# A change to a kernel

A Trainium2 kernel in raw Bass. Each change is traced through the code before it is run; then its result is given, and at the end why.

## The inputs

From the reference program:

~~~python
kernel_name = 'mk_hybrid_d1_jaxref_r8_09f96b'
~~~

The reference program's inputs, by name, type and shape:

~~~text
L0_attn_a_x: float32 [4, 256, 256]
L0_attn_a_w_dq: float32 [192, 256]
L0_attn_a_w_uq: float32 [256, 192]
L0_attn_a_w_dkv: float32 [64, 256]
L0_attn_a_w_uk: float32 [256, 64]
L0_attn_a_w_uv: float32 [256, 64]
L0_attn_a_w_qr: float32 [1024, 192]
L0_attn_a_w_kr: float32 [1024, 256]
L0_attn_a_w_out: float32 [256, 256]
L0_attn_b_Wq: float32 [256, 256]
L0_attn_b_Wk: float32 [256, 64]
L0_attn_b_Wv: float32 [256, 64]
L0_attn_b_Wo: float32 [256, 256]
L0_ffn_router_w: float32 [8, 256]
L0_ffn_Wg: float32 [8, 688, 256]
L0_ffn_Wu: float32 [8, 688, 256]
L0_ffn_Wd: float32 [8, 256, 688]
~~~

## The kernel

This version passes the check below. Parts that the changes do not touch are left out, as marked.

~~~python
import math
from contextlib import ExitStack
import numpy as np
import concourse.bass as bass
from concourse import mybir
F32 = mybir.dt.float32
BF16 = mybir.dt.bfloat16
U16 = mybir.dt.uint16
I32 = mybir.dt.int32
U32 = mybir.dt.uint32
ALU = mybir.AluOpType
ACT = mybir.ActivationFunctionType
AX = mybir.AxisListType.X
P = 128
B, S, D = 4, 256, 256
T = B * S
NT = T // P
KD = D // P
EPS = 1e-5
HA, HDA, RD, CQ, CKV = 16, 16, 64, 192, 64
HB, HDB, KVB = 32, 8, 8
GA, GB = HA // 4, HB // 4
SCALE_A = 1.0 / math.sqrt(HDA + RD)
SCALE_B = 1.0 / math.sqrt(HDB)
CQH = CQ // 2
RA = 96
PARTS = 3
RB = PARTS * PARTS * HDB
RBZ = 96
NEG = -1e30
E, I, TOPK = 8, 688, 2
IH = I // 2
GU = 2 * I
CH = [115, 115, 115, 115, 114, 114]
CO = [0, 115, 230, 345, 460, 574]
ROUTED = T * TOPK
SLOTS_T = (ROUTED - E) // P + E
# ... lines 38 to 52 left out
    masks = np.stack([np.concatenate([none, diag], 1), np.concatenate([diag.T, none], 1)], 1)
    sel = np.arange(PARTS * 32)[:, None] % 32 == np.arange(32)[None, :]
# ... lines 55 to 66 left out
def build_hybrid(nc, dr, out):
    ctx = ExitStack()
    with ctx:
# ... lines 70 to 73 left out
        wgu = sb("wgu", [P, E * KD * GU], F32)
        R1 = sb("R1", [P, E * 6 * D], F32)
        R2 = sb("R2", [P, 6144], F32)
        xres = sb("xres", [P, NT, D], F32)
        XN = sb("XN", [P, NT * D], F32)
        xnT = sb("xnT", [P, KD, T], F32)
        PTR = sb("PTR", [P, 2 * 3 * 512], F32)
        wqb = sb("wqb", [P, KD, D], F32)
        wkvb = sb("wkvb", [P, KD, 2 * KVB * HDB], F32)
        wob = sb("wob", [P, KD, D], F32)
        vaug = sb("vaug", [P, 2 * HA * 32], F32)
        rope = sb("rope", [P, 2, S], F32)
        ident = sb("ident_sb", [P, P], F32)
        identb = sb("identb_sb", [P, P], BF16)
        masks = sb("masks_sb", [P, 2, 2 * P], BF16)
        sel = sb("sel_sb", [PARTS * 32, 32], BF16)
        xn = XN[:, :].rearrange("p (t d) -> p t d", t=NT)
        wd = R1[0:CH[0], :]
        def room(o, n):
            return wgu[:, o:o + n]
# ... lines 94 to 105 left out
        vaug2 = room(o, 2 * HA * 32); o += 2 * HA * 32
# ... lines 107 to 117 left out
        PT = PTR[:, :].rearrange("p (n b s) -> p n b s", n=2, b=3)
        oun = XN[:, 0:512].rearrange("p (n s) -> p n s", n=2)
        otok = XN[:, 512:1024].rearrange("p (q d) -> p q d", q=2)
        oT = XN[:, 1024:1536].rearrange("p (k s) -> p k s", k=2)
        nmax = XN[:, 1536:1600].rearrange("p (q h) -> p q h", q=2)
        nrem = XN[:, 1600:1664].rearrange("p (q h) -> p q h", q=2)
# ... lines 124 to 130 stand in the diff
        var = stat[:, 64:72]
# ... lines 132 to 162 left out
        onesb = R2[:, o:o + 64].bitcast(BF16); o += 64
# ... lines 164 to 171 stand in the diff
        rem = XN[:, 0:512].rearrange("p (a s) -> p a s", a=2)
        qparts = XN[:, 512:2048].bitcast(BF16).rearrange("p (m n a s) -> p m n a s", m=2, n=PARTS, a=2)
        ropek = R2[:, 5632:6144].rearrange("p (c s) -> p c s", c=2)
        BK = [ctx.enter_context(nc.psum_tensor(f"bank{i}", [P, 512], F32)) for i in range(8)]
        xs_d = nc.dram_tensor("slots_in", [SLOTS, D], F32, kind="Internal").ap()
        ys_d = nc.dram_tensor("slots_out", [SLOTS, D], F32, kind="Internal").ap()
        q_d = nc.dram_tensor("q_parts", [B, PARTS * HDB, HB, S], BF16, kind="Internal").ap()
        k_d = nc.dram_tensor("k_parts", [B, PARTS * HDB, KVB, S], BF16, kind="Internal").ap()
# ... lines 180 to 183 left out
        s_wgu = sem("s_wgu")
# ... lines 185 to 191 left out
        AN = ("placed values scores maxima hi rest mid lo max_t max_e shifted exps pv pv_e out_t recips "
              "divided all_t all_e projected added")
        AT = {0: named("at0", AN), 2: named("at2", AN)}
        PA = named("pa", "item evac_s evac_v summed placed_k")
        PB = named("pb", "placed_2 item prod summed hi rest mid lo stored_k stored0 stored1 zeroed vall")
        FN = ("own consts logits count rank1 "
              "slot eid dlt exp1 scatter xs0 xs1 x_t x_e gu silu hid hid_t hte_v hte_s "
              "down y_e ys0 ys1 g0 g1 g2 g3 added")
        FF = {1: named("ff1", FN), 3: named("ff3", FN)}
        def later(eng, sem, count):
            if not (isinstance(count, int) and count == 0):
                eng.wait_ge(sem, count)
# ... lines 204 to 234 left out
        def norm_tensor(l):
            s = LN[l]
            for t in range(NT):
                nc.tensor.wait_ge(s["normed"], t + 1)
                if t >= 4:
                    nc.tensor.wait_ge(s["evac_v" if t % 2 else "evac_s"], (t - 4) // 2 + 1)
                for k in range(KD):
                    last = nc.tensor.transpose(BK[t % 4][:, k * P:(k + 1) * P], xn[:, t, k * P:(k + 1) * P], ident[:, :])
                last.then_inc(s["transposed"], 1)
        def wait_normed(eng, l):
            eng.wait_ge(LN[l]["evac_s"], NT // 2)
            eng.wait_ge(LN[l]["evac_v"], NT // 2)
# ... lines 247 to 374 stand in the diff
                                            start=kk == 0, stop=kk == KD - 1)
            last.then_inc(s["projected"], 1)
# ... lines 377 to 403 stand in the diff
            nc.vector.wait_ge(s["rest"], b + 1)
# ... lines 405 to 447 stand in the diff
        ROT = [2, 3, 4, 5, 9, 10, 11, 12]
        PLACED_A = 16 * (2 * 8 + 8)
        PLACED_K = 16 * 8
        def wait_item(eng, b, i):
            if i in BY_V:
# ... lines 453 to 464 left out
                    nc.tensor.wait_ge(AT[0]["maxima"], b * 3 * GA)
# ... lines 466 to 492 left out
                    nc.vector.tensor_copy(ckvT[:, :], bk[0:CKV, 0:S]).then_inc(PA["evac_v"], 1)
# ... lines 494 to 526 left out
                nc.gpsimd.tensor_tensor(dst[:, 1, :], t[:, 0, 1, :], t[:, 1, 0, :], ALU.add).then_inc(PA["summed"], 1)
# ... lines 528 to 542 left out
        PLACED_B = 16 * (PARTS + PARTS * PARTS)
        def project_b_tensor():
            s = PB
            for i in range(B + 1):
                bk = BK[i % 2]
                if i >= 2:
                    nc.tensor.wait_ge(s["prod"], i - 1)
                for a in range(2):
# ... lines 551 to 554 left out
                    else:
                        for b in range(B):
                            for kk in range(KD):
                                last = nc.tensor.matmul(bk[32 * b:32 * b + 32, a * S:(a + 1) * S],
                                                        wkvb[:, kk, a * 32:(a + 1) * 32], xnT[:, kk, b * S:(b + 1) * S],
                                                        start=kk == 0, stop=kk == KD - 1,
                                                        tile_position=(0, 32 * b), skip_group_check=True)
                last.then_inc(s["item"], 1)
            for t in range(NT):
                for kk in range(KD):
                    last = nc.tensor.matmul(BK[2][:, t * 64:(t + 1) * 64], xnT[:, kk, t * P:(t + 1) * P],
                                            wkvb[:, kk, 64:128], start=kk == 0, stop=kk == KD - 1)
# ... lines 567 to 573 stand in the diff
                nc.vector.wait_ge(s["summed"], i + 1)
                if i == 2:
                    nc.vector.wait_ge(s["stored_k"], 16 * B)
                elif i > 2:
                    nc.vector.wait_ge(s[f"stored{i % 2}"], 16)
# ... lines 579 to 599 left out
        def project_b_gpsimd():
            s = PB
            for i in range(B + 1):
                m = i % 2
                nc.gpsimd.wait_ge(s["prod"], i + 1)
                if i >= 2:
# ... lines 606 to 620 stand in the diff
                nc.scalar.wait_ge(PB["lo"], i + 1)
                for b in range(B) if i == 0 else [i - 1]:
                    if i == 0:
                        dst, src, stored = k_d[b], qparts[32 * b:32 * b + 32, 0, :, :, :], PB["stored_k"]
                    else:
                        dst, src, stored = q_d[b], qparts[:, i % 2, :, :, :], PB[f"stored{i % 2}"]
# ... lines 627 to 649 stand in the diff
                for kk in range(KD):
                    last = nc.tensor.matmul(BK[7][:, t * E:(t + 1) * E], xnT[:, kk, t * P:(t + 1) * P], rw[:, kk, :],
                                            start=kk == 0, stop=kk == KD - 1)
            last.then_inc(s["logits"], 1)
# ... lines 654 to 794 left out
        def tile_vector(l, i, n, p):
            s = FF[l]
            v = nc.vector
            for half in range(2):
                v.wait_ge(s["silu"], 2 * i + half + 1)
                v.wait_ge(s["gu"], 4 * i + 2 * half + 2)
                later(v, s["hid_t"], 2 * i)
                v.tensor_tensor(hh[:, half * IH:(half + 1) * IH], sg[:, half * IH:(half + 1) * IH],
                                BK[2 * half + 1][:, 0:IH], ALU.mult).then_inc(s["hid"], 1)
            v.wait_ge(s["hid_t"], 2 * i + 1)
            v.tensor_copy(hT[:, p, 0:4, :], BK[4][0:CH[0], :].rearrange("p (c s) -> p c s", c=4)).then_inc(s["hte_v"], 1)
# ... lines 806 to 812 stand in the diff
                if nxt:
                    tile_transpose(l, i + 1, n + p, 1 - p)
                tile_up(l, i, n, p, e)
                tile_down(l, i - 1, n + p - 1, 1 - p, before)
# ... lines 817 to 879 left out
        def combine_vector(l):
            s = FF[l]
            for t in range(NT):
                nc.vector.wait_ge(s[f"g{t % 4}"], 32 * (t // 4 + 1))
                nc.vector.scalar_tensor_tensor(out=xres[:, t, :], in0=yg[:, t % 4, 0, :], scalar=w01[:, 0, t:t + 1],
                                               in1=xres[:, t, :], op0=ALU.mult, op1=ALU.add).then_inc(s["own"], 1)
                owned[l] += 1
# ... lines 887 to 892 stand in the diff
            for dst, src in ((tri.bitcast(U16), "tri"), (onesb.bitcast(U16), "onesb"), (small, "small"), (rw, "rw")):
                nc.sync.dma_start(dst, dr[src]).then_inc(s["consts"], 16)
# ... lines 895 to 897 left out
        def _(sp):
# ... lines 899 to 901 left out
            for dst, src in ((ident[:, :], "ident"), (identb[:, :].bitcast(U16), "identb"), (masks[:, :, :].bitcast(U16), "masks"),
                             (sel[:, :].bitcast(U16), "sel"), (rope[:, :, :], "rope_a")):
                sp.dma_start(dst, dr[src]).then_inc(s_const, 16)
            for dst, src in ((wdq, "wdq"), (wdkv, "wdkv"), (wkr, "wkr"), (wuq, "wuq"), (wuk, "wuk"), (wuv, "wuv"),
                             (wqr, "wqr"), (woa, "woa")):
# ... lines 907 to 914 stand in the diff
            for b in range(B):
                place_a_sync(b)
            sp.wait_ge(AT[0]["shifted"], (B - 1) * 3 * GA)
            sp.wait_ge(PA["placed_k"], B * PLACED_K)
            sp.wait_ge(AT[0]["placed"], B * PLACED_A)
            wdv = R1[:, :].rearrange("p (e m) -> p e m", e=E)
            for e in range(E):
                sp.dma_start(wdv[0:CH[0], e, 0:4 * D], dr["wd4"][e]).then_inc(s_wd, 16)
                sp.dma_start(wdv[0:CH[5], e, 4 * D:6 * D], dr["wd2"][e]).then_inc(s_wd, 16)
            sp.wait_ge(AT[0]["pv"], (B - 1) * GA)
# ... lines 925 to 932 stand in the diff
            sp.dma_start(rope[:, :, :], dr["rope_b"]).then_inc(s_const, 16)
# ... lines 934 to 943 stand in the diff
            for t in range(NT):
                sp.wait_ge(FF[3]["added"], t + 1)
                sp.dma_start(od[:, t, :], xres[:, t, :]).then_inc(s_out, 16)
            sp.wait_ge(s_out, 16 * NT)
# ... lines 948 to 968 left out
        def _(dve):
# ... lines 970 to 972 left out
# ... lines 973 to 996 stand in the diff
            combine_vector(3)
        @block.scalar
        def _(act):
# ... lines 1000 to 1004 left out
            for b in range(B):
                if b > 0:
# ... lines 1007 to 1013 stand in the diff
            experts_scalar(1)
# ... lines 1015 to 1027 stand in the diff
        @block.tensor
        def _(pe):
# ... lines 1030 to 1032 left out
            pe.wait_ge(s_wa, 16 * 8)
# ... lines 1034 to 1047 stand in the diff
            route_tensor(1)
            experts_tensor(1)
            norm_tensor(2)
# ... lines 1051 to 1064 stand in the diff
            route_tensor(3)
# ... lines 1066 to 1095 left out
    dr = {n: nc.dram_tensor(f"in_{n}", v.shape, mybir.dt.from_np(v.dtype), kind="ExternalInput").ap()
          for n, v in arrays.items()}
# ... lines 1098 to 1101 left out
~~~

## The check

Each version is built for the chip and then run in the instruction-level simulator with its race detector on. The run must end, and the outputs must be finite and agree with the reference within bounds. A version can fail by a data race, a semaphore race, a deadlock, NaN or inf, wrong values, a read of memory that it has not written, or a refusal by the build. The simulator fills memory that was never written with NaN and refuses most reads of bytes that still belong to an earlier tile.

## Change 1, to the kernel above

~~~diff
--- before.py
+++ after.py
@@ -124,7 +124,7 @@
         rec = XN[:, 1664:1672].rearrange("p (q j) -> p q j", q=2)
         nparts = XN[:, 1672:1768].bitcast(BF16).rearrange("p (q n h) -> p q n h", q=2, n=PARTS)
         npartf = XN[:, 1672:1768].bitcast(BF16).rearrange("p (q m) -> p q m", q=2)
-        nT = XN[0:PARTS * 32, 1768:1896].bitcast(BF16)
+        nTs = [XN[0:PARTS * 32, c:c + 128].bitcast(BF16) for c in (1768, 1896)]
         stat = sb("stat", [P, 112], F32)
         bst = stat[:, 0:NT * 6].rearrange("p (t n) -> p t n", t=NT)
         mv = stat[:, 48:48 + NT * 2].rearrange("p (t n) -> p t n", t=NT)
@@ -164,8 +164,9 @@
         small = R2[:, o:o + 160]; o += 160
         assert o <= 6144, o
         yg = PTR[:, 0:2048].rearrange("p (n k d) -> p n k d", n=4, k=2)
-        qsb = R2[0:RBZ, 0:HB * S // 2].bitcast(BF16).rearrange("p (h s) -> p h s", h=HB)
-        ksb = R2[0:RBZ, 4096:4096 + KVB * S // 2].bitcast(BF16).rearrange("p (h s) -> p h s", h=KVB)
+        heads_b = [room(6 * KD * GU, (HB + KVB) * S // 2), R2[:, 0:(HB + KVB) * S // 2]]
+        qsb = [st[0:RBZ, 0:HB * S // 2].bitcast(BF16).rearrange("p (h s) -> p h s", h=HB) for st in heads_b]
+        ksb = [st[0:RBZ, HB * S // 2:].bitcast(BF16).rearrange("p (h s) -> p h s", h=KVB) for st in heads_b]
         vall = R2[:, 5120:5120 + NT * 64].rearrange("p (t n) -> p t n", t=NT)
         rtb = PTR[:, 0:2048].rearrange("p (m c a s) -> p m c a s", m=2, c=2, a=2)
         rsb = PTR[:, 2048:3072].rearrange("p (m a s) -> p m a s", m=2, a=2)
@@ -247,128 +248,148 @@
         def heads(l, b=0):
             if l == 0:
                 return GA, (lambda h: qst[b % 2][:, h, :]), (lambda h: kst[b % 2][:, h, :]), (lambda h: h), HDA, SCALE_A, woa
-            return GB, (lambda h: qsb[:, h, :]), (lambda h: ksb[:, h // 4, :]), (lambda h: h // 4), HDB, SCALE_B, wob
-        def scores_tensor(l, b, groups):
+            return (GB, (lambda h: qsb[b % 2][:, h, :]), (lambda h: ksb[b % 2][:, h // 4, :]), (lambda h: h // 4), HDB,
+                    SCALE_B, wob)
+        def values_of(l, b):
+            n = HA if l == 0 else KVB
+            return (vaug2 if l == 0 and b % 2 == 0 else vaug)[:, 0:2 * n * 32].rearrange("p (n h c) -> p n h c", n=2, c=32)
+        def banks(l, g, shifted):
+            first = 3 * (g % 2) if l == 0 else 0 if shifted else 3
+            return BK[first:first + 3]
+        def scores_tensor(l, b, g):
             s = AT[l]
             G, q, k, v, hd, scale, wo = heads(l, b)
-            for g in groups:
-                if g == 0 and l == 0:
-                    if b == 0:
-                        nc.tensor.wait_ge(PA["evac_v"], 2 * len(BY_V))
-                        nc.tensor.wait_ge(PA["evac_s"], 2 * len(BY_S))
-                    nc.tensor.wait_ge(PA["placed_k"], b * PLACED_K + PLACED_K)
-                    nc.tensor.wait_ge(s["placed"], b * PLACED_A + PLACED_A)
-                if g == 0 and l == 2:
-                    if isinstance(b, int) and b == 0:
-                        nc.tensor.wait_ge(PB["vall"], 1)
-                        nc.tensor.wait_ge(PB["prod"], B + 1)
-                    nc.tensor.wait_ge(s["placed"], b * PLACED_B + PLACED_B)
-                if g == G // 2 and l == 2:
-                    nc.tensor.wait_ge(PB["placed_2"], b * PLACED_B + PLACED_B)
-                bank = BK[3 * (g % 2):3 * (g % 2) + 3]
-                if g >= 2:
+            bank = banks(l, g, False)
+            if g == 0 and l == 0:
+                if b == 0:
+                    nc.tensor.wait_ge(PA["evac_v"], 2 * len(BY_V))
+                    nc.tensor.wait_ge(PA["evac_s"], 2 * len(BY_S))
+                nc.tensor.wait_ge(PA["placed_k"], b * PLACED_K + PLACED_K)
+                nc.tensor.wait_ge(s["placed"], b * PLACED_A + PLACED_A)
+            if g == 0 and l == 2:
+                if b == 0:
+                    nc.tensor.wait_ge(PB["vall"], 1)
+                    nc.tensor.wait_ge(PB["prod"], B + 1)
+                nc.tensor.wait_ge(s["placed"], b * PLACED_B + PLACED_B)
+            if g == G // 2 and l == 2:
+                nc.tensor.wait_ge(PB["placed_2"], b * PLACED_B + PLACED_B)
+            def free(i):
+                if l == 2:
+                    later(nc.tensor, s["maxima"], max(3 * (b * G + g - 1) + i + 1, 0))
+                    if i == 2 and g == 0:
+                        later(nc.tensor, s["max_e"], b)
+                elif i == 0 and g >= 2:
                     nc.tensor.wait_ge(s["maxima"], b * 3 * G + 3 * (g - 1))
-                nc.tensor.matmul(bank[0][:, :].rearrange("p (n s) -> p n s", n=4), identb[:, :],
-                                 masks[:, 0, None, P:2 * P].broadcast_to([P, 4, P]),
+            free(0)
+            nc.tensor.matmul(bank[0][:, :].rearrange("p (n s) -> p n s", n=4), identb[:, :],
+                             masks[:, 0, None, P:2 * P].broadcast_to([P, 4, P]),
+                             start=True, stop=False, skip_group_check=True)
+            for j in range(4):
+                h = 4 * g + j
+                last = nc.tensor.matmul(bank[0][:, j * P:(j + 1) * P], q(h)[:, 0:P], k(h)[:, 0:P],
+                                        start=False, stop=j == 3, skip_group_check=True)
+            last.then_inc(s["scores"], 1)
+            for i in range(2):
+                free(1 + i)
+                nc.tensor.matmul(bank[1 + i][:, :].rearrange("p (n s) -> p n s", n=2)[:, :, P:S], identb[:, :],
+                                 masks[:, 0, None, P:2 * P].broadcast_to([P, 2, P]),
                                  start=True, stop=False, skip_group_check=True)
-                for j in range(4):
-                    h = 4 * g + j
-                    last = nc.tensor.matmul(bank[0][:, j * P:(j + 1) * P], q(h)[:, 0:P], k(h)[:, 0:P],
-                                            start=False, stop=j == 3, skip_group_check=True)
+                for j in range(2):
+                    h = 4 * g + 2 * i + j
+                    last = nc.tensor.matmul(bank[1 + i][:, j * S:(j + 1) * S], q(h)[:, P:S], k(h)[:, :],
+                                            start=False, stop=j == 1, skip_group_check=True)
                 last.then_inc(s["scores"], 1)
-                for i in range(2):
-                    nc.tensor.matmul(bank[1 + i][:, :].rearrange("p (n s) -> p n s", n=2)[:, :, P:S], identb[:, :],
-                                     masks[:, 0, None, P:2 * P].broadcast_to([P, 2, P]),
-                                     start=True, stop=False, skip_group_check=True)
-                    for j in range(2):
-                        h = 4 * g + 2 * i + j
-                        last = nc.tensor.matmul(bank[1 + i][:, j * S:(j + 1) * S], q(h)[:, P:S], k(h)[:, :],
-                                                start=False, stop=j == 1, skip_group_check=True)
-                    last.then_inc(s["scores"], 1)
-        def attend_tensor(l, b):
-            s = AT[l]
-            G, q, k, v, hd, scale, wo = heads(l, b)
-            va = (vaug2 if l == 0 and b % 2 == 0 else vaug)[:, 0:2 * v(4 * G - 1) * 32 + 64].rearrange(
-                "p (n h c) -> p n h c", n=2, c=32)
+        def max_tensor(l, b):
+            s = AT[l]
             nc.tensor.wait_ge(s["lo"], b + 1)
-            later(nc.tensor, s["all_e"], b)
+            if l == 0:
+                later(nc.tensor, s["all_e"], b)
             for t in range(2):
-                last = nc.tensor.transpose(BK[7][0:PARTS * 32, :].bitcast(BF16)[:, t * P:(t + 1) * P],
+                last = nc.tensor.transpose(BK[5 if l else 7][0:PARTS * 32, :].bitcast(BF16)[:, t * P:(t + 1) * P],
                                            npartf[:, t, :], identb[:, :])
             last.then_inc(s["max_t"], 1)
-            nc.tensor.wait_ge(s["max_e"], b + 1)
-            if l == 0 and 0 < b < B - 1:
-                nc.tensor.wait_ge(PA["evac_v"], (b + 2) * len(BY_V))
-                nc.tensor.wait_ge(PA["evac_s"], (b + 2) * len(BY_S))
-            def pv(g):
-                n = g % 2
-                nc.tensor.wait_ge(s["exps"], b * 3 * G + 3 * (g + 1))
-                if g == 0:
-                    later(nc.tensor, s["added"], b)
-                    if l == 0:
-                        nc.tensor.wait_ge(PA["evac_s"], (b + 1) * len(BY_S))
-                    else:
-                        nc.tensor.wait_ge(s["values"], b + 1)
-                else:
-                    nc.tensor.wait_ge(s["pv_e"], b * G + g)
-                for j in range(4):
-                    nc.tensor.matmul(BK[6][32 * j:32 * j + 32, 0:S], va[:, 0, v(4 * g + j), :],
-                                     PT[:, n, j // 2, (j % 2) * S:(j % 2 + 1) * S],
-                                     start=True, stop=False, skip_group_check=True, tile_position=(0, 32 * j))
-                for j in range(4):
-                    last = nc.tensor.matmul(BK[6][32 * j:32 * j + 32, P:S], va[:, 1, v(4 * g + j), :],
-                                            PT[:, n, 2, j * P:(j + 1) * P],
-                                            start=False, stop=True, skip_group_check=True, tile_position=(0, 32 * j))
-                last.then_inc(s["pv"], 1)
-            def out_t(g):
-                nc.tensor.wait_ge(s["pv_e"], b * G + g + 1)
-                if g >= 1:
-                    nc.tensor.wait_ge(s["divided"], b * G + g)
-                for t in range(2):
-                    last = nc.tensor.transpose(BK[7][:, t * P:(t + 1) * P], oun[:, g % 2, t * P:(t + 1) * P], ident[:, :])
-                last.then_inc(s["out_t"], 1)
-            for g in range(G + 2):
-                if g < G:
-                    bank = BK[3 * (g % 2):3 * (g % 2) + 3]
-                    if g < 2:
-                        nc.tensor.wait_ge(s["maxima"], (b + 1) * 3 * G)
-                    else:
-                        nc.tensor.wait_ge(s["exps"], b * 3 * G + 3 * (g - 1))
-                    for i in range(2):
-                        nc.tensor.matmul(bank[i][:, :].rearrange("p (n s) -> p n s", n=2)[:, :, 0:P], identb[:, :],
-                                         masks[:, 1, None, 0:P].broadcast_to([P, 2, P]),
-                                         start=True, stop=False, skip_group_check=True)
-                        for j in range(2):
-                            h = 4 * g + 2 * i + j
-                            nc.tensor.matmul(bank[i][:, j * S:(j + 1) * S], sel[:, h:h + 1].broadcast_to([PARTS * 32, P]),
-                                             nT[:, :], start=False, stop=False, skip_group_check=True)
-                            last = nc.tensor.matmul(bank[i][:, j * S:(j + 1) * S], k(h)[:, 0:P], q(h)[:, :],
-                                                    start=False, stop=j == 1, skip_group_check=True)
-                        last.then_inc(s["shifted"], 1)
-                    nc.tensor.matmul(bank[2][:, :].rearrange("p (n s) -> p n s", n=4), identb[:, :],
-                                     masks[:, 1, None, 0:P].broadcast_to([P, 4, P]),
-                                     start=True, stop=False, skip_group_check=True)
-                    for j in range(4):
-                        h = 4 * g + j
-                        nc.tensor.matmul(bank[2][:, j * P:(j + 1) * P], sel[:, h:h + 1].broadcast_to([PARTS * 32, P]),
-                                         nT[:, P:S], start=False, stop=False, skip_group_check=True)
-                        last = nc.tensor.matmul(bank[2][:, j * P:(j + 1) * P], k(h)[:, P:S], q(h)[:, P:S],
-                                                start=False, stop=j == 3, skip_group_check=True)
-                    last.then_inc(s["shifted"], 1)
-                if 1 <= g <= G:
-                    pv(g - 1)
-                if g >= 2:
-                    out_t(g - 2)
-        def out_tensor(l, b):
-            s = AT[l]
-            G, q, k, v, hd, scale, wo = heads(l)
+        def shifted_tensor(l, b, g):
+            s = AT[l]
+            G, q, k, v, hd, scale, wo = heads(l, b)
+            bank, nT = banks(l, g, True), nTs[b % 2]
+            if g == 0:
+                nc.tensor.wait_ge(s["max_e"], b + 1)
+            def free(i):
+                if l == 2:
+                    later(nc.tensor, s["exps"], max(3 * (b * G + g - 1) + i + 1, 0))
+                elif i == 0 and g < 2:
+                    nc.tensor.wait_ge(s["maxima"], (b + 1) * 3 * G)
+                elif i == 0:
+                    nc.tensor.wait_ge(s["exps"], b * 3 * G + 3 * (g - 1))
+            for i in range(2):
+                free(i)
+                nc.tensor.matmul(bank[i][:, :].rearrange("p (n s) -> p n s", n=2)[:, :, 0:P], identb[:, :],
+                                 masks[:, 1, None, 0:P].broadcast_to([P, 2, P]),
+                                 start=True, stop=False, skip_group_check=True)
+                for j in range(2):
+                    h = 4 * g + 2 * i + j
+                    nc.tensor.matmul(bank[i][:, j * S:(j + 1) * S], sel[:, h:h + 1].broadcast_to([PARTS * 32, P]),
+                                     nT[:, :], start=False, stop=False, skip_group_check=True)
+                    last = nc.tensor.matmul(bank[i][:, j * S:(j + 1) * S], k(h)[:, 0:P], q(h)[:, :],
+                                            start=False, stop=j == 1, skip_group_check=True)
+                last.then_inc(s["shifted"], 1)
+            free(2)
+            nc.tensor.matmul(bank[2][:, :].rearrange("p (n s) -> p n s", n=4), identb[:, :],
+                             masks[:, 1, None, 0:P].broadcast_to([P, 4, P]),
+                             start=True, stop=False, skip_group_check=True)
+            for j in range(4):
+                h = 4 * g + j
+                nc.tensor.matmul(bank[2][:, j * P:(j + 1) * P], sel[:, h:h + 1].broadcast_to([PARTS * 32, P]),
+                                 nT[:, P:S], start=False, stop=False, skip_group_check=True)
+                last = nc.tensor.matmul(bank[2][:, j * P:(j + 1) * P], k(h)[:, P:S], q(h)[:, P:S],
+                                        start=False, stop=j == 3, skip_group_check=True)
+            last.then_inc(s["shifted"], 1)
+        def pv_tensor(l, b, g):
+            s = AT[l]
+            G, q, k, v, hd, scale, wo = heads(l, b)
+            va, n = values_of(l, b), g % 2
+            nc.tensor.wait_ge(s["exps"], b * 3 * G + 3 * (g + 1))
+            later(nc.tensor, s["pv_e"], b * G + g)
+            if g == (2 if l else 0):
+                later(nc.tensor, s["added"], b)
+            if g == 0 and l == 0:
+                nc.tensor.wait_ge(PA["evac_s"], (b + 1) * len(BY_S))
+            elif g == 0:
+                nc.tensor.wait_ge(s["values"], b + 1)
+            for j in range(4):
+                nc.tensor.matmul(BK[6][32 * j:32 * j + 32, 0:S], va[:, 0, v(4 * g + j), :],
+                                 PT[:, n, j // 2, (j % 2) * S:(j % 2 + 1) * S],
+                                 start=True, stop=False, skip_group_check=True, tile_position=(0, 32 * j))
+            for j in range(4):
+                last = nc.tensor.matmul(BK[6][32 * j:32 * j + 32, P:S], va[:, 1, v(4 * g + j), :],
+                                        PT[:, n, 2, j * P:(j + 1) * P],
+                                        start=False, stop=True, skip_group_check=True, tile_position=(0, 32 * j))
+            last.then_inc(s["pv"], 1)
+        def out_t_tensor(l, b, g):
+            s = AT[l]
+            G = heads(l)[0]
+            nc.tensor.wait_ge(s["pv_e"], b * G + g + 1)
+            later(nc.tensor, s["divided"], b * G + g)
+            if g == 0:
+                later(nc.tensor, s["all_e"], b)
+            for t in range(2):
+                last = nc.tensor.transpose(BK[7][:, t * P:(t + 1) * P], oun[:, g % 2, t * P:(t + 1) * P], ident[:, :])
+            last.then_inc(s["out_t"], 1)
+        def all_t_tensor(l, b):
+            s = AT[l]
+            G = heads(l)[0]
             nc.tensor.wait_ge(s["divided"], b * G + G)
             for kk in range(KD):
                 for t in range(2):
                     last = nc.tensor.transpose(BK[7][:, (2 * kk + t) * P:(2 * kk + t + 1) * P],
                                                otok[:, t, kk * P:(kk + 1) * P], ident[:, :])
             last.then_inc(s["all_t"], 1)
+        def project_tensor(l, b):
+            s = AT[l]
+            G, wo = heads(l)[0], heads(l)[6]
             nc.tensor.wait_ge(s["all_e"], b + 1)
+            if l == 2 and b < B - 1:
+                nc.tensor.wait_ge(s["pv_e"], (b + 1) * G + 2)
             for t in range(2):
                 for kk in range(KD):
                     last = nc.tensor.matmul(BK[6][:, t * D:(t + 1) * D], oT[:, kk, t * P:(t + 1) * P], wo[:, kk, :],
@@ -377,27 +398,26 @@
         def add_vector(l, b):
             s = AT[l]
             nc.vector.wait_ge(s["projected"], b + 1)
-            xb = xres[:, bass.ds(2 * b, 2), :]
+            xb = xres[:, 2 * b:2 * b + 2, :]
             nc.vector.tensor_tensor(xb, xb, BK[6][:, :].rearrange("p (q d) -> p q d", q=2), ALU.add).then_inc(s["added"], 1)
-        def maxima_vector(l, b, before):
-            s = AT[l]
-            G, q, k, v, hd, scale, wo = heads(l)
+        def maxima_vector(l, b, g):
+            s = AT[l]
+            G = heads(l)[0]
+            bank = banks(l, g, False)
+            nc.vector.wait_ge(s["scores"], b * 3 * G + 3 * g + 1)
+            nc.vector.tensor_reduce(nmax[:, 0, 4 * g:4 * g + 4], bank[0][:, :].rearrange("p (n s) -> p n s", n=4),
+                                    AX, ALU.max, negate=True).then_inc(s["maxima"], 1)
+            for i in range(2):
+                nc.vector.wait_ge(s["scores"], b * 3 * G + 3 * g + 2 + i)
+                nc.vector.tensor_reduce(nmax[:, 1, 4 * g + 2 * i:4 * g + 2 * i + 2],
+                                        bank[1 + i][:, :].rearrange("p (n s) -> p n s", n=2),
+                                        AX, ALU.max, negate=True).then_inc(s["maxima"], 1)
+        def parts_vector(l, b):
+            s = AT[l]
+            G = heads(l)[0]
             nh = 4 * G
-            for g in range(G):
-                bank = BK[3 * (g % 2):3 * (g % 2) + 3]
-                nc.vector.wait_ge(s["scores"], b * 3 * G + 3 * g + 1)
-                if g == 0:
-                    later(nc.vector, s["max_t"], b)
-                nc.vector.tensor_reduce(nmax[:, 0, 4 * g:4 * g + 4], bank[0][:, :].rearrange("p (n s) -> p n s", n=4),
-                                        AX, ALU.max, negate=True).then_inc(s["maxima"], 1)
-                for i in range(2):
-                    nc.vector.wait_ge(s["scores"], b * 3 * G + 3 * g + 2 + i)
-                    nc.vector.tensor_reduce(nmax[:, 1, 4 * g + 2 * i:4 * g + 2 * i + 2],
-                                            bank[1 + i][:, :].rearrange("p (n s) -> p n s", n=2),
-                                            AX, ALU.max, negate=True).then_inc(s["maxima"], 1)
-                if g == 3 and before:
-                    add_vector(l, b - 1)
             nc.vector.wait_ge(s["maxima"], (b + 1) * 3 * G)
+            later(nc.vector, s["max_t"], b)
             nc.vector.tensor_copy(nparts[:, :, 0, 0:nh], nmax[:, :, 0:nh]).then_inc(s["hi"], 1)
             nc.vector.wait_ge(s["hi"], b + 1)
             nc.vector.tensor_tensor(nrem[:, :, 0:nh], nmax[:, :, 0:nh], nparts[:, :, 0, 0:nh], ALU.subtract).then_inc(s["rest"], 1)
@@ -405,43 +425,131 @@
             nc.vector.tensor_copy(nparts[:, :, 1, 0:nh], nrem[:, :, 0:nh]).then_inc(s["mid"], 1)
             nc.vector.wait_ge(s["mid"], b + 1)
             nc.vector.tensor_tensor(nparts[:, :, 2, 0:nh], nrem[:, :, 0:nh], nparts[:, :, 1, 0:nh], ALU.subtract).then_inc(s["lo"], 1)
-        def attend_vector(l, b):
-            s = AT[l]
-            G, q, k, v, hd, scale, wo = heads(l)
-            def divide(g):
-                tt = BK[7][:, 0:S].rearrange("p (q j c) -> p q j c", q=2, c=32)
-                nc.vector.wait_ge(s["out_t"], b * G + g + 1)
-                nc.vector.reciprocal(rec[:, :, :], tt[:, :, :, hd]).then_inc(s["recips"], 1)
-                nc.vector.wait_ge(s["recips"], b * G + g + 1)
-                if g == 0:
-                    later(nc.vector, s["all_t"], b)
-                nc.vector.tensor_tensor(otok[:, :, 4 * g * hd:4 * (g + 1) * hd].rearrange("p q (j c) -> p q j c", j=4),
-                                        tt[:, :, :, 0:hd], rec[:, :, :, None].broadcast_to([P, 2, 4, hd]),
-                                        ALU.mult).then_inc(s["divided"], 1)
-            for g in range(G):
-                nc.vector.wait_ge(s["pv"], b * G + g + 1)
-                if g >= 2:
-                    nc.vector.wait_ge(s["out_t"], b * G + g - 1)
-                nc.vector.tensor_copy(oun[:, g % 2, :], BK[6][:, 0:S]).then_inc(s["pv_e"], 1)
-                if g >= 1:
-                    divide(g - 1)
-            divide(G - 1)
-        def attend_scalar(l, b):
-            s = AT[l]
-            G, q, k, v, hd, scale, wo = heads(l)
+        def pv_vector(l, b, g):
+            s = AT[l]
+            n = b * heads(l)[0] + g
+            nc.vector.wait_ge(s["pv"], n + 1)
+            later(nc.vector, s["out_t"], max(n - 1, 0))
+            nc.vector.tensor_copy(oun[:, g % 2, :], BK[6][:, 0:S]).then_inc(s["pv_e"], 1)
+        def divide_vector(l, b, g):
+            s = AT[l]
+            G, hd = heads(l)[0], heads(l)[4]
+            tt = BK[7][:, 0:S].rearrange("p (q j c) -> p q j c", q=2, c=32)
+            nc.vector.wait_ge(s["out_t"], b * G + g + 1)
+            nc.vector.reciprocal(rec[:, :, :], tt[:, :, :, hd]).then_inc(s["recips"], 1)
+            nc.vector.wait_ge(s["recips"], b * G + g + 1)
+            if g == 0:
+                later(nc.vector, s["all_t"], b)
+            nc.vector.tensor_tensor(otok[:, :, 4 * g * hd:4 * (g + 1) * hd].rearrange("p q (j c) -> p q j c", j=4),
+                                    tt[:, :, :, 0:hd], rec[:, :, :, None].broadcast_to([P, 2, 4, hd]),
+                                    ALU.mult).then_inc(s["divided"], 1)
+        def max_scalar(l, b):
+            s = AT[l]
             nc.scalar.wait_ge(s["max_t"], b + 1)
-            nc.scalar.activation(nT[:, :], BK[7][0:PARTS * 32, :].bitcast(BF16)[:, 0:S], ACT.Copy).then_inc(s["max_e"], 1)
-            for g in range(G):
-                bank = BK[3 * (g % 2):3 * (g % 2) + 3]
-                for i in range(3):
-                    nc.scalar.wait_ge(s["shifted"], b * 3 * G + 3 * g + i + 1)
-                    if i == 0:
-                        later(nc.scalar, s["pv"], b * G + max(g - 1, 0))
-                    nc.scalar.activation(PT[:, g % 2, i, :], bank[i][:, :], ACT.Exp, scale=scale).then_inc(s["exps"], 1)
+            nc.scalar.activation(nTs[b % 2][:, :], BK[5 if l else 7][0:PARTS * 32, :].bitcast(BF16)[:, 0:S],
+                                 ACT.Copy).then_inc(s["max_e"], 1)
+        def exps_scalar(l, b, g):
+            s = AT[l]
+            G, scale = heads(l)[0], heads(l)[5]
+            n = b * G + g
+            for i in range(3):
+                nc.scalar.wait_ge(s["shifted"], 3 * n + i + 1)
+                if i == 0:
+                    later(nc.scalar, s["pv"], max(n - 1, 0))
+                nc.scalar.activation(PT[:, g % 2, i, :], banks(l, g, True)[i][:, :], ACT.Exp, scale=scale).then_inc(s["exps"], 1)
         def out_scalar(l, b):
             s = AT[l]
             nc.scalar.wait_ge(s["all_t"], b + 1)
             nc.scalar.activation(oT[:, :, :], BK[7][:, :].rearrange("p (k s) -> p k s", k=KD), ACT.Copy).then_inc(s["all_e"], 1)
+        def attend_a_tensor(b):
+            max_tensor(0, b)
+            nc.tensor.wait_ge(AT[0]["max_e"], b + 1)
+            if 0 < b < B - 1:
+                nc.tensor.wait_ge(PA["evac_v"], (b + 2) * len(BY_V))
+                nc.tensor.wait_ge(PA["evac_s"], (b + 2) * len(BY_S))
+            for g in range(GA + 2):
+                if g < GA:
+                    shifted_tensor(0, b, g)
+                if 1 <= g <= GA:
+                    pv_tensor(0, b, g - 1)
+                if g >= 2:
+                    out_t_tensor(0, b, g - 2)
+        def maxima_a_vector(b):
+            for g in range(GA):
+                maxima_vector(0, b, g)
+                if g == 3 and b > 0:
+                    add_vector(0, b - 1)
+            parts_vector(0, b)
+        def attend_a_vector(b):
+            for g in range(GA):
+                pv_vector(0, b, g)
+                if g >= 1:
+                    divide_vector(0, b, g - 1)
+            divide_vector(0, b, GA - 1)
+        def attend_a_scalar(b):
+            max_scalar(0, b)
+            for g in range(GA):
+                exps_scalar(0, b, g)
+        RUN = B * GB
+        def scores_in(n):
+            b, g = n // GB + 1, n % GB
+            if b >= B or g == GB - 1:
+                return []
+            return [(b, 0), (b, 1)] if g == 0 else [(b, g + 1)]
+        def attend_b_tensor():
+            for g in range(GB):
+                scores_tensor(2, 0, g)
+            max_tensor(2, 0)
+            for n in range(RUN + 3):
+                b, g = n // GB, n % GB
+                ahead = scores_in(n)
+                if g == 0 and ahead:
+                    scores_tensor(2, *ahead.pop(0))
+                if n < RUN:
+                    shifted_tensor(2, b, g)
+                if g == 2 and b > 0:
+                    all_t_tensor(2, b - 1)
+                if g == 3 and b > 0 or n == RUN + 2:
+                    project_tensor(2, b - 1)
+                for bb, gg in ahead:
+                    scores_tensor(2, bb, gg)
+                if 1 <= n <= RUN:
+                    pv_tensor(2, (n - 1) // GB, (n - 1) % GB)
+                if 2 <= n < RUN + 2:
+                    out_t_tensor(2, (n - 2) // GB, (n - 2) % GB)
+                if g == GB - 1 and b < B - 1:
+                    max_tensor(2, b + 1)
+        def attend_b_vector():
+            for g in range(GB):
+                maxima_vector(2, 0, g)
+            parts_vector(2, 0)
+            for n in range(RUN + 3):
+                b, g = n // GB, n % GB
+                ahead = scores_in(n)
+                if g == 0 and ahead:
+                    maxima_vector(2, *ahead.pop(0))
+                if g == 3 and b > 0 or n == RUN + 2:
+                    add_vector(2, b - 1)
+                for bb, gg in ahead:
+                    maxima_vector(2, bb, gg)
+                if g == GB - 1 and b < B - 1:
+                    parts_vector(2, b + 1)
+                if 1 <= n <= RUN:
+                    pv_vector(2, (n - 1) // GB, (n - 1) % GB)
+                if 2 <= n < RUN + 2:
+                    divide_vector(2, (n - 2) // GB, (n - 2) % GB)
+        def attend_b_scalar():
+            max_scalar(2, 0)
+            for n in range(RUN + 3):
+                b, g = n // GB, n % GB
+                if n < RUN:
+                    exps_scalar(2, b, g)
+                    if g == 0:
+                        values_b_scalar(b)
+                if g == 2 and b > 0:
+                    out_scalar(2, b - 1)
+                if g == GB - 1 and b < B - 1:
+                    max_scalar(2, b + 1)
         ITEMS = 13
         BY_V = [1, 2, 3, 4, 5, 9, 10, 11, 12]
         BY_S = [0, 6, 7, 8]
@@ -567,7 +675,6 @@
             last.then_inc(s["item"], 1)
         def project_b_vector():
             s = PB
-            nc.vector.memset(R2[64:RBZ, 0:5120], 0.0).then_inc(s["zeroed"], 1)
             def split(i):
                 hi, mid, lo = (qparts[:, i % 2, n, :, :] for n in range(PARTS))
                 rs = rsb[:, i % 2, :, :]
@@ -606,15 +713,17 @@
                     nc.gpsimd.wait_ge(s["lo"], i - 1)
                 nc.gpsimd.tensor_tensor(rsb[:, m, 0, :], rtb[:, m, 0, 0, :], rtb[:, m, 1, 1, :], ALU.subtract)
                 nc.gpsimd.tensor_tensor(rsb[:, m, 1, :], rtb[:, m, 0, 1, :], rtb[:, m, 1, 0, :], ALU.add).then_inc(s["summed"], 1)
+            nc.gpsimd.wait_ge(s["summed"], B + 1)
+            nc.gpsimd.memset(heads_b[1][64:RBZ, :], 0.0).then_inc(s["zeroed"], 1)
         def project_b_scalar():
             store_b_scalar()
             nc.scalar.wait_ge(PB["item"], B + 2)
             nc.scalar.activation(vall[:, :, :], BK[2][:, :].rearrange("p (t n) -> p t n", t=NT), ACT.Copy).then_inc(PB["vall"], 1)
         def values_b_scalar(b):
-            va = vaug[:, 0:2 * KVB * 32].rearrange("p (n h c) -> p n h c", n=2, c=32)
+            va = values_of(2, b)
             nc.scalar.wait_ge(PB["vall"], 1)
             later(nc.scalar, AT[2]["pv"], b * GB)
-            nc.scalar.activation(va[:, :, :, 0:HDB], vall[:, bass.ds(2 * b, 2), :].rearrange("p n (h c) -> p n h c", c=HDB),
+            nc.scalar.activation(va[:, :, :, 0:HDB], vall[:, 2 * b:2 * b + 2, :].rearrange("p n (h c) -> p n h c", c=HDB),
                                  ACT.Copy).then_inc(AT[2]["values"], 1)
         def store_b_scalar():
             for i in range(B + 1):
@@ -627,23 +736,25 @@
                     nc.scalar.dma_start(dst.rearrange("(m i) h s -> (i h) m s", i=HDB // 2),
                                         src.rearrange("p n a s -> p (n a) s")).then_inc(stored, 16)
         def place_b_sync(b):
+            if b < 2:
+                nc.sync.wait_ge(PB["zeroed"], b + 1)
+            if b == 0:
+                nc.sync.wait_ge(PB["stored_k"], 16 * B)
+            nc.sync.wait_ge(PB[f"stored{(b + 1) % 2}"], 16 * (b // 2 + 1))
+            if b == 1:
+                nc.sync.wait_ge(AT[2]["placed"], PLACED_B)
+                nc.sync.wait_ge(PB["placed_2"], PLACED_B)
             for half in range(2):
-                if isinstance(b, int) and b == 0:
-                    nc.sync.wait_ge(PB["zeroed"], 1)
-                    nc.sync.wait_ge(PB["stored_k"], 16 * B)
-                    nc.sync.wait_ge(PB["stored1"], 16)
-                else:
-                    nc.sync.wait_ge(AT[2]["shifted"], (b - 1) * 3 * GB + (half + 1) * 3 * GB // 2)
+                if b >= 2:
+                    nc.sync.wait_ge(AT[2]["shifted"], (b - 2) * 3 * GB + (half + 1) * 3 * GB // 2)
                 s = PB["placed_2"] if half else AT[2]["placed"]
                 hq, hk = slice(half * HB // 2, (half + 1) * HB // 2), slice(half * KVB // 2, (half + 1) * KVB // 2)
                 for m in range(PARTS):
                     r = m * PARTS * HDB
-                    nc.sync.dma_start(qsb[r:r + PARTS * HDB, hq, :],
-                                      q_d[bass.ds(b, 1), :, hq, :].rearrange("o r h s -> (o r) h s")).then_inc(s, 16)
+                    nc.sync.dma_start(qsb[b % 2][r:r + PARTS * HDB, hq, :], q_d[b, :, hq, :]).then_inc(s, 16)
                     for n in range(PARTS):
-                        nc.sync.dma_start(ksb[r + n * HDB:r + (n + 1) * HDB, hk, :],
-                                          k_d[bass.ds(b, 1), m * HDB:(m + 1) * HDB, hk, :].rearrange("o r h s -> (o r) h s")
-                                          ).then_inc(s, 16)
+                        nc.sync.dma_start(ksb[b % 2][r + n * HDB:r + (n + 1) * HDB, hk, :],
+                                          k_d[b, m * HDB:(m + 1) * HDB, hk, :]).then_inc(s, 16)
         def route_tensor(l):
             s = FF[l]
             for t in range(NT):
@@ -806,7 +917,7 @@
         def experts_tensor(l):
             s = FF[l]
             nc.tensor.wait_ge(s["eid"], 1)
-            nc.tensor.wait_ge(s_wgu, 16 * E)
+            nc.tensor.wait_ge(s_wgu, 16 * (E if l == 1 else E + 2))
             def step(i, n, p, nxt=True):
                 e, before = expert_of(i), expert_of(i - 1)
                 tile_hidden(l, i - 1, n + p - 1, 1 - p)
@@ -887,6 +998,9 @@
                 nc.vector.wait_ge(s["own"], owned[l])
                 nc.vector.scalar_tensor_tensor(out=xres[:, t, :], in0=yg[:, t % 4, 1, :], scalar=w01[:, 1, t:t + 1],
                                                in1=xres[:, t, :], op0=ALU.mult, op1=ALU.add).then_inc(s["added"], 1)
+        def load_gate_up(e):
+            nc.sync.dma_start(wgu[:, e * KD * GU:(e + 1) * KD * GU].rearrange("p (k n) -> p k n", k=KD),
+                              dr["wgu"][e].rearrange("(k p) n -> p k n", p=P)).then_inc(s_wgu, 16)
         def route_consts_sync(l):
             s = FF[l]
             nc.sync.wait_ge(AT[l - 1]["projected"], B)
@@ -907,8 +1021,7 @@
                 sp.dma_start(dst, dr[src]).then_inc(s_wa, 16)
             sp.wait_ge(s_wa, 16 * 8)
             for e in range(3):
-                sp.dma_start(wgu[:, e * KD * GU:(e + 1) * KD * GU].rearrange("p (k n) -> p k n", k=KD),
-                             dr["wgu"][e].rearrange("(k p) n -> p k n", p=P)).then_inc(s_wgu, 16)
+                load_gate_up(e)
             for dst, src in ((wqb[:, :, :], "wqb"), (wkvb[:, :, :], "wkvb"), (wob[:, :, :], "wob")):
                 sp.dma_start(dst, dr[src].rearrange("(k p) n -> p k n", p=P)).then_inc(s_wb, 16)
             sp.wait_ge(s_init, INIT)
@@ -925,8 +1038,7 @@
             for e in range(3, E):
                 if e == 5:
                     sp.wait_ge(AT[0]["shifted"], B * 3 * GA)
-                sp.dma_start(wgu[:, e * KD * GU:(e + 1) * KD * GU].rearrange("p (k n) -> p k n", k=KD),
-                             dr["wgu"][e].rearrange("(k p) n -> p k n", p=P)).then_inc(s_wgu, 16)
+                load_gate_up(e)
             route_consts_sync(1)
             experts_sync(1)
             sp.wait_ge(PA["evac_v"], B * len(BY_V))
@@ -934,10 +1046,11 @@
             sp.wait_ge(FF[1]["eid"], 1)
             sp.dma_start(ropek, dr["rope_k"]).then_inc(s_const, 16)
             place_b_sync(0)
-            sp.wait_ge(PB["stored0"], 16 * 2)
-            sp.wait_ge(PB["stored1"], 16 * 2)
-            with sp.Fori(1, B) as b:
+            for b in range(1, B):
                 place_b_sync(b)
+            sp.wait_ge(AT[2]["shifted"], (B - 1) * 3 * GB)
+            for e in range(6, E):
+                load_gate_up(e)
             route_consts_sync(3)
             experts_sync(3)
             od = out.rearrange("(t p) d -> p t d", p=P)
@@ -973,24 +1086,21 @@
             project_a_vector(0)
             project_a_vector(1)
             for b in range(B):
-                maxima_vector(0, b, b > 0)
+                maxima_a_vector(b)
                 if 0 < b < B - 1:
                     project_a_vector(b + 1)
-                attend_vector(0, b)
+                attend_a_vector(b)
             add_vector(0, B - 1)
             norm_vector(1, lambda t: (AT[0]["added"], B))
             route_vector(1)
             experts_vector(1)
+            dve.wait_ge(FF[1]["gu"], 4 * SLOTS_T)
+            dve.memset(heads_b[0][64:RBZ, :], 0.0).then_inc(PB["zeroed"], 1)
             combine_vector(1)
             norm_vector(2, lambda t: (FF[1]["added"], t + 1))
             dve.wait_ge(s_const, 16 * 7)
             project_b_vector()
-            maxima_vector(2, 0, False)
-            attend_vector(2, 0)
-            with dve.Fori(1, B) as b:
-                maxima_vector(2, b, True)
-                attend_vector(2, b)
-            add_vector(2, B - 1)
+            attend_b_vector()
             norm_vector(3, lambda t: (AT[2]["added"], B))
             route_vector(3)
             experts_vector(3)
@@ -1007,7 +1117,7 @@
                     out_scalar(0, b - 1)
                 if 0 < b < B - 1:
                     project_a_scalar(b + 1)
-                attend_scalar(0, b)
+                attend_a_scalar(b)
             out_scalar(0, B - 1)
             norm_scalar(1)
             route_scalar(1)
@@ -1015,13 +1125,7 @@
             norm_scalar(2)
             project_b_scalar()
             act.wait_ge(s_init, INIT + 1)
-            values_b_scalar(0)
-            attend_scalar(2, 0)
-            with act.Fori(1, B) as b:
-                out_scalar(2, b - 1)
-                values_b_scalar(b)
-                attend_scalar(2, b)
-            out_scalar(2, B - 1)
+            attend_b_scalar()
             norm_scalar(3)
             route_scalar(3)
             experts_scalar(3)
@@ -1034,14 +1138,16 @@
             project_a_tensor(0)
             project_a_tensor(1)
             for b in range(B):
-                scores_tensor(0, b, range(2))
-                if b > 0:
-                    out_tensor(0, b - 1)
-                scores_tensor(0, b, range(2, GA))
+                for g in range(GA):
+                    if g == 2 and b > 0:
+                        all_t_tensor(0, b - 1)
+                        project_tensor(0, b - 1)
+                    scores_tensor(0, b, g)
                 if 0 < b < B - 1:
                     project_a_tensor(b + 1)
-                attend_tensor(0, b)
-            out_tensor(0, B - 1)
+                attend_a_tensor(b)
+            all_t_tensor(0, B - 1)
+            project_tensor(0, B - 1)
             norm_tensor(1)
             wait_normed(pe, 1)
             pe.wait_ge(FF[1]["consts"], 16 * 4)
@@ -1051,14 +1157,7 @@
             wait_normed(pe, 2)
             pe.wait_ge(s_wb, 16 * 3)
             project_b_tensor()
-            scores_tensor(2, 0, range(GB))
-            attend_tensor(2, 0)
-            with pe.Fori(1, B) as b:
-                scores_tensor(2, b, range(2))
-                out_tensor(2, b - 1)
-                scores_tensor(2, b, range(2, GB))
-                attend_tensor(2, b)
-            out_tensor(2, B - 1)
+            attend_b_tensor()
             norm_tensor(3)
             wait_normed(pe, 3)
             pe.wait_ge(FF[3]["consts"], 16 * 4)
~~~

### Trace

1. Hunks in order.
- `nT` becomes `nTs`, XN columns 1768:1896 and 1896:2024.
- `qsb`/`ksb` double-buffered: slot 0 in `wgu` from 6·KD·GU, slot 1 in R2[0:5120].
- Attention split into per-group functions; layer 2 scores use BK3–5, shifted BK0–2, max transpose BK5; new `attend_b_*` pipelines over n = 0..34.
- Zeroing of rows 64:96 moves to GpSimd (slot 1) and VectorE (slot 0); both increment `zeroed`.
- `place_b_sync` unrolled with new waits; experts 6, 7 reloaded; `s_wgu` wait becomes 16·10 for layer 3.

2. Space. Slot 0 starts at 6·2·1376 = 16512 and holds 40·256/2 = 5120 columns, ending at 21632 < 8·2752 = 22016. It overlaps experts 6 and 7 only, the two reloaded. `nTs[1]` ends at 2024 < 2048. No new tensor.

3. `zeroed`. The VectorE memset follows `gu` ≥ 4·SLOTS_T, taken as layer 1's last `wgu` read. Can GpSimd's increment satisfy the wait for 1? It follows `summed` ≥ 5, which needs `prod`, incremented in `project_b_vector`, later on the in-order VectorE queue than the memset; the norm and tensor stages between depend on VectorE instructions issued after it. `place_b_sync(0)` waits 1, `place_b_sync(1)` waits 2. Slot 0 first, slot 1 second.

4. `stored` waits. Batch b is stored at i = b+1 into `stored{(b+1)%2}`: b=0 → `stored1` 16, b=1 → `stored0` 16, b=2 → `stored1` 32, b=3 → `stored0` 32. These equal `16 * (b // 2 + 1)`. The second store on each semaphore follows `split`'s wait for 16.

5. `placed` shared by batches. PLACED_B = 192; each half issues 12 DMAs = 192. The Trainium skill, DMA: Bandwidth & Descriptors, warns that two DMAs in flight on one semaphore can fill each other's count. For b=1 the sync engine waits 192 on both before issuing. For b=2, half 0 waits `shifted` ≥ 12. `scores_tensor(2,1,0)`, which waits `placed` ≥ 384, is issued at n=0 before `shifted_tensor(2,0,0)`, so that wait precedes. Half 1 waits `shifted` ≥ 24 (n=7); `placed_2` ≥ 384 is waited by scores (1,4) at n=3. For b=3: 36 (n=11) against scores (2,0) at n=8; 48 (n=15) against scores (2,4) at n=11. Each batch's increments come after the previous count was observed. Slot reuse: `shifted` ≥ 12 covers heads 0–15 of batch 0, the half overwritten; scores (2,0) at n=8 needs only that. No cycle.

6. Score banks. With N = 8b+g, `free(i)` waits `maxima` ≥ 3(N−1)+i+1, the previous group's read of bank i. N=0 gives −2, −1, 0, clamped and skipped. BK5: `max_tensor(2,0)` waits `lo` 1, after all 24 maxima. Scores (1,0) with i=2 waits `max_e` ≥ 1, the ScalarE copy out of BK5. `max_tensor(2,1)` at n=7 waits `lo` 2; `parts_vector(2,1)` sits at VectorE's n=7 before `pv_vector(0,6)`, needing maxima 48 (scores (1,7) at n=6) and `max_t` 1. BK0–2 first use is covered by `vall` and `prod` waits in scores (0,0).

7. `nmax` reuse. `maxima_vector(2,1,0)` writes `nmax` straight after `parts_vector(2,0)`. Its last `nmax` read increments `rest`, and `wait_ge(s["rest"], b + 1)` follows on VectorE. `nparts` rewrite waits `max_t` ≥ b.

8. `nTs` reuse. `max_scalar(2,2)` writes `nTs[0]` after `max_t` 3; ScalarE earlier waited `shifted` counts of batch 1, above 24, so batch 0's reads ended. Layer 0 writes `nTs[1]` at b=1 before `shifted_tensor` reads it, ordered by `max_e`.

9. BK6 in layer 2, batch boundary 0→1. Tensor order: n=9 pv(1,0), n=10 pv(1,1), n=11 project(0), pv(1,2). Each pv waits `pv_e` ≥ 8b+g. `project_tensor` waits `pv_e` ≥ 10, the copy of pv(1,1), done at VectorE's n=10. pv(1,2) waits `added` ≥ 1; VectorE runs `add_vector(2,0)` at n=11, ahead of `pv_vector(1,2)`. Last batch: project(3) at n=34 waits `all_e` 4, behind `divided` 32 and `pv_e` 32.

10. BK7. out_t(0,7) at n=9; `all_t_tensor(2,0)` at n=10 waits `divided` 8, from VectorE n=9; out_t(1,0) later in n=10 waits `all_e` 1. ScalarE n=10: exps(1,2) needs shifted n=10 (issued before all_t) and `pv` ≥ 9 (n=9), then `out_scalar`. pv(1,1) at n=10 needs exps ≥ 30, ScalarE n=9. No cycle. At n=34: b=4, g=2, so all_t(3), project(3), `out_scalar(2,3)` and `add_vector(2,3)` all run. At n=32, 33 `scores_in` is empty. `oT` rewrite at out_scalar(1) follows all_t(1), gated through `added` 1 by pv(1,2).

11. `vaug` values. `values_b_scalar(1)` at ScalarE n=8 waits `pv` ≥ 8; pv(0,7) at tensor n=8 needs exps 24 (ScalarE n=7) and follows shifted(1,0), which waits `max_e` 2 (ScalarE n=7). pv(1,0) waits `values` 2. The `values_of` widths, 1024 and 512, match the old expression (2·15·32+64; 2·7·32+64).

12. VectorE–tensor order at n=8. VectorE: maxima (2,0), (2,1), pv_vector(0,7), divide(0,6). Tensor: scores (2,0), shifted, scores (2,1), pv, out_t(0,6) needing `pv_e` 7 and `divided` 6, both from VectorE n=7. `pv_vector` waits `out_t` ≥ n−1, from the tensor's previous trip. Progress holds.

13. Layer 0. pv now waits `pv_e` ≥ 4b also at g=0 and `added` b as before. Scores for g<2 carry no bank wait, as in the old loop; previous exps are covered by pv(G−1)'s `exps` wait. out_t g=0 waits `divided` 4b and `all_e` b; BK7's max copy is covered by `max_e`. Order of projection at g=2 is unchanged.

14. Reload. It waits `shifted` ≥ 72, the end of batch 2, last user of slot 0; batch 2's scores precede. `s_wgu` goes 128 → 160 after layer 1 observed 128; layer 3 waits 160.

15. Slot 1 memset on GpSimd, R2 rows 64:96, columns 0:5120: partition start 64, SBUF, legal. R2 held layer 1's routing and expert data; the `summed` chain lies after `combine_vector(1)` and the layer 2 norm. `vall` at 5120 and `ropek` at 5632 are outside. Placement of rows 64–71 waits `zeroed` 2. GpSimd's program is left out; tensor reads of zero rows are ordered through `placed`.

16. Weighing. No wait count disagrees, no cycle appeared at n=0, 8–11 or 34, and both slots are zeroed and placed before use. The riskiest new access is the shared BK6 write of `project_tensor` between pv groups, closed by `wait_ge(s["pv_e"], (b + 1) * G + 2)` and the `added` wait at g=2; the two-engine `zeroed` count is the residual risk. The forecast is a pass.

Verdict before the run: it passes the check (chance of passing: 72 in 100).

### Result

The version passed the check.

## Why change 1 passed

A near version failed with a data race:

~~~text
RaceCondition: Serialization hazard (Pool instruction with Q7 core 4 writing SBUF partitions 64-79 then Pool instruction with Q7 core 0 writing SBUF partitions 64-79): the earlier instruction is Pool instruction #118 and engine Pool is only synchronized with Pool instructions through #114 when the current instruction issues; two Q7 cores both reading, or both writing, the same 16 SBUF partitions at the same time can corrupt data and hang the Pool engine (seen on trn2 hardware). Make the Pool engine wait for the earlier instruction's completion before it issues the current one.
Earlier instruction:
[cut]
~~~

From that version to this one:

~~~diff
--- before.py
+++ after.py
@@ -714,5 +714,5 @@
                 nc.gpsimd.tensor_tensor(rsb[:, m, 0, :], rtb[:, m, 0, 0, :], rtb[:, m, 1, 1, :], ALU.subtract)
                 nc.gpsimd.tensor_tensor(rsb[:, m, 1, :], rtb[:, m, 0, 1, :], rtb[:, m, 1, 0, :], ALU.add).then_inc(s["summed"], 1)
-            nc.gpsimd.wait_ge(s["prod"], B + 1)
+            nc.gpsimd.wait_ge(s["summed"], B + 1)
             nc.gpsimd.memset(heads_b[1][64:RBZ, :], 0.0).then_inc(s["zeroed"], 1)
         def project_b_scalar():
~~~

The most fragile spot was the new `nc.gpsimd.memset(heads_b[1][64:RBZ, :], 0.0)` at the end of `project_b_gpsimd`.

The rule comes from the message: two Q7 cores must not write the same 16 partitions at once, whatever the columns. Cores count from the operand's start partition. The subtract and add into `rsb` start at partition 0, so core 4 writes 64–79. The memset starts at 64, so core 0 writes 64–79. This is the pair the message names, and #118 is likely the last trip's subtract or add. The Trainium skill, GPSIMD Engine Reference, states that consecutive Pool instructions are no barrier between cores, and that completion needs all eight.

The line `nc.gpsimd.wait_ge(s["summed"], B + 1)` closes it. Only the add increments `summed`, once per trip over five trips, so 5 means the last add has completed on every core.

The near version waited on `prod` ≥ 5. The last trip had already passed that count at `wait_ge(s["prod"], i + 1)`, so the wait orders nothing on Pool. Against this hazard the subtract and add need no such wait between them, because both start at partition 0 and keep the same core on each partition; they also write disjoint columns of `rsb`. The hazard is real on trn2; a chip run of either version: not run.

The trace in hindsight. No step named the Q7 core hazard, so the pass was reached without the risk the near version exposes. Steps 3 and 15 cite the `summed` wait only for the `zeroed` order and for R2 reuse, and step 16 ranks BK6 as riskiest. Steps 5, 9 and 10 carried the forecast; their counts recount correctly.

Step 15's "GpSimd's program is left out" holds for the engine block that calls the GpSimd helpers, which is not printed. The subtract, add, `summed` wait and memset of `project_b_gpsimd` are printed, so the hazard could be read from them.

Step 3 guessed that `gu` ≥ 4·SLOTS_T (92) marks the last `wgu` read. Step 15's account of R2's earlier contents rests partly on left-out lines. The run settles both, and the two-engine `zeroed` doubt, for the checker.

To carry over. When a GpSimd instruction is added whose operand starts at a different partition from its Pool neighbour's, check which Q7 core serves each 16 partitions in both.
